# A change to a kernel

A Trainium2 kernel in raw Bass. Each change is traced through the code before it is run; then its result is given, and at the end why.

## The inputs

From the reference program:

~~~python
kernel_name = 'mk_cond_seq_d1_seqx_r4_b30a02'
~~~

The reference program's inputs, by name, type and shape:

~~~text
x: float32 [2, 1024, 256]
cond_1024: float32 [2, 256]
L0_cond_norm1_w: float32 [256]
L0_cond_film1_w: float32 [256, 512]
L0_cond_film1_b: float32 [512]
L0_cond_q_w: float32 [256, 256]
L0_cond_q_b: float32 [256]
L0_cond_k_w: float32 [256, 256]
L0_cond_k_b: float32 [256]
L0_cond_v_w: float32 [256, 256]
L0_cond_v_b: float32 [256]
L0_cond_proj_w: float32 [256, 256]
L0_cond_proj_b: float32 [256]
L0_cond_norm2_w: float32 [256]
L0_cond_film2_w: float32 [256, 512]
L0_cond_film2_b: float32 [512]
L0_cond_mlp_w1: float32 [256, 1024]
L0_cond_mlp_b1: float32 [1024]
L0_cond_mlp_w2: float32 [1024, 256]
L0_cond_mlp_b2: float32 [256]
~~~

## The kernel

This version passes the check below. Parts that the changes do not touch are left out, as marked.

~~~python
from contextlib import ExitStack
import concourse.bass as bass
from concourse import mybir
F32 = mybir.dt.float32
F32R = mybir.dt.float32r
ALU = mybir.AluOpType
ACT = mybir.ActivationFunctionType
AX_X = mybir.AxisListType.X
ds = bass.ds
P = 128
HI, LO = 0, 1
PASSES = [(LO, HI), (HI, LO), (HI, HI)]
EPS = 1e-6
NORM, FB, VB, B1 = (0, 8), (2, 10), 6, 14
NVEC = 22
def film_block_kernel(nc, x, vectors, rows, qk_weights, vp_weights, k_w, film1_wT, film2_wT, out_bias,
                      mlp_w1, mlp_w2, out):
    B, N, D = x.shape
    H = mlp_w1.shape[2]
    DT = D // P
    HT = H // P
    KT = N // P
    TILES = B * KT
    GT = 4
    GW = GT * P
    GROUPS = TILES // GT
    SCALE = float(D) ** -0.5
    LAG = 4
    EARLY = 4
    Q = 32
    QT = P // Q
    VW = D + 2
    assert (B, D, GROUPS, TILES % 2, GW) == (2, 256, 4, 0, 512)
    KW = D + 2
    ctx = ExitStack()
    with ctx:
        def sb(name, shape, dt=F32):
            return ctx.enter_context(nc.sbuf_tensor(name, shape, dt))
        def sem(name):
            return ctx.enter_context(nc.semaphore(name))
        psum = ctx.enter_context(nc.psum_tensor("psum", [P, 8, 512], F32))
        x_rows = sb("x_rows", [P, TILES, D])
        hT = sb("hT", [P, 2, DT, B * N], F32R)
        G_all = sb("G_all", [P, TILES, 2, DT, P], F32R)
        V_all = sb("V_all", [P, TILES, 2, D], F32R)
# ... lines 46 to 51 left out
        keys_first = sb("keys_first", [P, 2, QT, KT, Q])
        crossing = nc.dram_tensor("crossing", [TILES, P, N], F32)
        rows_crossing = nc.dram_tensor("rows_crossing", [GROUPS, P, GT * D], F32)
        xn = sb("xn", [P, GT, D])
        h_full = sb("h_full", [P, DT, GW])
        ident = sb("ident", [P, P])
        vcol = sb("vcol", [P, NVEC])
        add_row = sb("add_row", [P, 2, D])
        coef = sb("coef", [P, 2, B, 2 * DT])
        film_sum = sb("film_sum", [P, 2, B, 2 * DT])
        small = sb("small", [P, 8])
        sumsq = sb("sumsq", [P, 2 * TILES])
        meansq = sb("meansq", [P, 2 * TILES])
# ... lines 65 to 71 left out
        at = [0]
        def weight(width):
            part = raw[:, at[0]:at[0] + DT * width]
            at[0] += DT * width
            return part.rearrange("p (t n) -> p t n", t=DT)
        qk_raw, wvT, wp = weight(D + KW), weight(D), weight(D)
        wqT, wkT = qk_raw[:, :, 0:D], qk_raw[:, :, D:]
        QK_END, VP_END = DT * (D + KW), at[0]
        film_wT = [weight(2 * D).rearrange("p t n -> p (t n)").rearrange("p (k d) -> p k d", d=D) for _ in range(2)]
        cond_rows = [keys_first[:, 0, :, :, :].rearrange("p a k n -> p (a k n)")[:, 0:B * D].rearrange(
            "p (r n) -> p r n", n=D), xn[:, 0:B, :]]
        turned = [turned_even[:, :], raw[:, VP_END:VP_END + N]]
        w1_raw, w2_raw = raw[:, 0:DT * H], raw[:, 0:HT * D]
        turned_rows = raw[:, 0:GT * D]
        columns_first = raw[:, GT * D:2 * GT * D].rearrange("p (a d j n) -> p a d j n", a=QT, d=DT, j=GT)
        flat_probs = probs[:, :, :].rearrange("p a n -> p (a n)")
        bv_wide = flat_probs[:, 0:DT * P].rearrange("p (t n) -> p t n", t=DT)
        wk = flat_probs[:, 256:256 + DT * D].rearrange("p (t n) -> p t n", t=DT)
        bias_rows = flat_probs[:, 768:768 + 2 * D].rearrange("p (r n) -> p r n", n=D)
        gelu_full = flat_probs[:, 0:1024].rearrange("p (a n) -> p a n", a=2)
        gelu = G_all[:, :, :, :, :].rearrange("p t a d n -> p (t a d n)").rearrange(
            "p (m a n) -> p m a n", m=HT, a=2)
# ... lines 94 to 98 left out
        w2_parts = w2[:, :, :, :].rearrange("p t a n -> p a t n")
        def bank(i, w=512):
            return psum[:, i, 0:w]
        vec_in, wvp_in, rows_in, w1_in = map(sem, ("vec_in", "wvp_in", "rows_in", "w1_in"))
        w2_in = [sem(f"w2_in{n}") for n in range(4)]
        wqk_in = [sem(f"wqk_in{e}") for e in range(DT)]
        film_in = [sem("film1_in"), sem("film2_in")]
# ... lines 106 to 110 left out
        half_added = sem("half_added")
        rows_turned, rows_out, columns_in = sem("rows_turned"), sem("rows_out"), sem("columns_in")
        zeroed, ident_ready, ones_ready = sem("zeroed"), sem("ident_ready"), sem("ones_ready")
        k_in, wide_in, film_sums = sem("k_in"), sem("wide_in"), sem("film_sums")
        shift_ready, coef_ready = sem("shift_ready"), sem("coef_ready")
        qk_done, qk_hi, qk_ready = sem("qk_done"), sem("qk_hi"), sem("qk_ready")
        vp_done, vp_hi, vp_ready = sem("vp_done"), sem("vp_hi"), sem("vp_ready")
        bias_ready = sem("bias_ready")
        wide_ready, addrow_done, addrow_ready = sem("wide_ready"), sem("addrow_done"), sem("addrow_ready")
# ... lines 120 to 122 left out
        xT_done, h_done, h_hi, h_ready = sem("xT_done"), sem("h_done"), sem("h_hi"), sem("h_ready")
        G_done, G_hi, G_ready = sem("G_done"), sem("G_hi"), sem("G_ready")
        V_done, V_hi, V_ready = sem("V_done"), sem("V_hi"), sem("V_ready")
# ... lines 126 to 130 left out
        key_terms, bias2_added, bias_scaled = map(sem, ("key_terms", "bias2_added", "bias_scaled"))
# ... lines 132 to 137 left out
        def _(sp):
            def load(dst, src, done):
                sp.dma_start(dst, src).then_inc(done, 16)
            def load_x(g):
                b, t = divmod(g * GT, KT)
                load(x_rows[:, g * GT:(g + 1) * GT, :], x_v[:, b, t:t + GT, :], x_in[g])
            load(x_rows[:, 0:GT // 2, :], x_v[:, 0, 0:GT // 2, :], x_half_in)
            load(x_rows[:, GT // 2:GT, :], x_v[:, 0, GT // 2:GT, :], x_in[0])
            for e in range(DT):
                load(qk_raw[:, e, :], qk_weights[:, e, :], wqk_in[e])
            load(vcol[:, :], vectors, vec_in)
            load(cond_rows[0], rows[0:B, :].partition_broadcast(P), wide_in)
            load(film_wT[0], film1_wT, film_in[0])
            load(raw[:, QK_END:VP_END], vp_weights, wvp_in)
            load_x(1)
            load(wk, k_w, k_in)
            load(bias_rows[:, :, :], rows[B:B + 2, :].partition_broadcast(P), k_in)
            load(add_row[:, :, :], out_bias.partition_broadcast(P), rows_in)
            load_x(2)
            load_x(3)
            load(film_wT[1], film2_wT, film_in[1])
            sp.wait_ge(addrow_done, 1)
            load(w1_raw.rearrange("p (t n) -> p t n", t=DT), mlp_w1, w1_in)
            sp.wait_ge(coef_ready, B)
            sp.wait_ge(xT_done, GROUPS)
            load(cond_rows[1], rows[0:B, :].partition_broadcast(P), wide_in)
            for t in range(TILES):
                if 5 <= t < 9:
                    sp.wait_ge(mlp_ready, t - 4)
                    load(w2_raw[:, (t - 5) * 512:(t - 4) * 512].rearrange("p (t n) -> p t n", n=D),
                         mlp_w2[:, (t - 5) * 2:(t - 4) * 2, :], w2_in[t - 5])
                sp.wait_ge(turned_out[t % 2], 16 * (t // 2 + 1))
                if t >= 2:
                    sp.wait_ge(probsT_ready, t - 1)
                for q in range(QT):
                    sp.dma_start(
# ... lines 174 to 176 left out
            def cross_rows(g):
                sp.wait_ge(rows_turned, g)
                sp.dma_start(rows_crossing[g, :, :], turned_rows).then_inc(rows_out, 16)
                sp.wait_ge(rows_out, 16 * g)
                sp.wait_ge(h_done, DT * (GROUPS + g))
                for q in range(QT):
                    sp.dma_start(
                        columns_first[q * Q:(q + 1) * Q, :, :, :, :].rearrange("p a d j n -> p a (d j n)"),
                        rows_crossing[g, :, q * GT * DT * Q:(q + 1) * GT * DT * Q].rearrange("(a p) n -> p a n", p=Q),
                    ).then_inc(columns_in, 16)
            def store_rows(g):
                b, first = divmod(g * GT, KT)
                for j, end in ((0, 2), (2, 3), (3, 4)) if g == GROUPS - 1 else ((0, 2), (2, 4)):
                    sp.wait_ge(rows_done, TILES + g * GT + end)
                    sp.dma_start(out_v[:, b, first + j:first + end, :],
                                 x_rows[:, g * GT + j:g * GT + end, :]).then_inc(stored, 16)
# ... lines 193 to 196 left out
            for g in range(1, GROUPS):
                store_rows(g)
            sp.wait_ge(stored, 16 * (TILES // 2 + 1))
        @block.gpsimd
        def _(pool):
            pool.memset(ident[:, :], 0.0).then_inc(zeroed, 1)
            pool.memset(power[:, :], -0.5).then_inc(ones_ready, 1)
            pool.wait_ge(zeroed, 1)
            pool.affine_select(out=ident[:, :], in_=ident[:, :], compare_op=ALU.not_equal, fill=1.0,
                               base=0, pattern=[[-1, P]], channel_multiplier=1).then_inc(ident_ready, 1)
            pool.wait_ge(ones_ready, 1)
            def inverse_rms(n):
                cols = ds(n * GT, GT)
                pool.wait_ge(sq_done, n + 1)
                if n < GROUPS:
                    pool.wait_ge(dve_sq_done, n + 1)
                pool.tensor_scalar(meansq[:, cols], sumsq[:, cols], 1.0 / D, EPS, ALU.mult, ALU.add
                                   ).then_inc(mean_done, 1)
                pool.wait_ge(mean_done, n + 1)
                pool.tensor_tensor(rstd[:, cols], meansq[:, cols], power[:, :], ALU.pow).then_inc(rstd_done, 1)
            def high_columns(n, g):
                for d in range(DT):
                    pool.wait_ge(h_done, n * DT + d + 1)
                    pool.tensor_scalar(hT[:, HI, d, g * GW:(g + 1) * GW], h_full[:, d, :], 1.0, 0.0, ALU.mult, ALU.add
                                       ).then_inc(h_hi, 1)
            def normed_rows(n, tiles):
                pool.wait_ge(rstd_done, n + 1)
                for j in tiles:
                    t = n * GT + j
                    pool.tensor_scalar(xn[:, j, :], x_rows[:, t, :], rstd[:, t:t + 1], 0.0, ALU.mult, ALU.add
                                       ).then_inc(xn_done, 1)
            inverse_rms(0)
            normed_rows(0, range(GT // 2, GT))
            pool.wait_ge(vec_in, 16)
            pool.wait_ge(ident_ready, 1)
            for d in range(DT):
                pool.tensor_scalar(bv_wide[:, d, :], ident[:, :], 0.0, vcol[:, VB + d:VB + d + 1], ALU.mult, ALU.add
                                   ).then_inc(wide_ready, 1)
            for g in range(1, GROUPS):
                if g > 2:
                    inverse_rms(g)
                high_columns(g - 1, g - 1)
                if g <= 2:
                    inverse_rms(g)
                pool.wait_ge(xT_done, g)
                normed_rows(g, range(GT if g > 1 else GT - 1))
            high_columns(GROUPS - 1, GROUPS - 1)
            def split_weights(src, dst, chunk, first):
                pool.tensor_scalar(dst[:, HI], src, 1.0, 0.0, ALU.mult, ALU.add).then_inc(mlp_hi, 1)
                pool.wait_ge(mlp_hi, first + chunk + 1)
                pool.tensor_tensor(dst[:, LO], src, dst[:, HI].bitcast(F32), ALU.subtract).then_inc(mlp_ready, 1)
            def split_w1(chunk):
                s = slice(chunk * 512, chunk * 512 + 512)
                split_weights(w1_raw[:, s], w1_flat[:, :, s], chunk, 0)
            def split_w2(chunk):
                tiles = slice(2 * chunk, 2 * chunk + 2)
                split_weights(w2_raw.rearrange("p (t n) -> p t n", n=D)[:, tiles, :], w2_parts[:, :, tiles, :], chunk, 4)
            def second_bias(t):
                row = x_rows[:, ds(t, 1), :].rearrange("p t n -> p (t n)")
                pool.tensor_tensor(row, row, add_row[:, 1, :], ALU.add).then_inc(bias2_added, 1)
            pool.wait_ge(addrow_ready, 1)
            pool.wait_ge(xn_done, TILES)
# ... lines 259 to 286 left out
        def _(act):
            def squares(g, tiles=GT):
                act.wait_ge(x_in[g] if g > 0 else x_half_in, 16)
                for j in range(tiles):
                    t = g * GT + j
                    last = act.activation(V_all[:, t, 0, :], x_rows[:, t, :], ACT.Square,
                                          accum_out=sumsq[:, t:t + 1])
                last.then_inc(sq_done, 1)
            def columns(n, which, b, first=0):
                act.wait_ge(xT_done, n + 1)
                for d in range(DT):
                    act.activation(h_full[:, d, :], bank(first + d), ACT.Identity, bias=coef[:, which, b, DT + d],
                                   scale=coef[:, which, b, d]).then_inc(h_done, 1)
            def high_G(g):
                for d in range(DT):
                    act.wait_ge(G_done, DT * g + d + 1)
                    act.activation(G_all[:, g * GT:(g + 1) * GT, HI, d, :],
                                   bank(2 + d).rearrange("p (t n) -> p t n", t=GT), ACT.Identity,
                                   bias=small[:, d:d + 1]).then_inc(G_hi, 1)
            def high_V(g, tiles=range(GT)):
                for j in tiles:
                    act.wait_ge(V_done, GT * g + j + 1)
                    act.copy(V_all[:, g * GT + j, HI, :], bank(4 + j, D)).then_inc(V_hi, 1)
            squares(0, GT // 2)
            for i in range(DT):
                act.wait_ge(qk_done, i + 1)
                act.activation(qk_w[:, HI, i, :], bank(4 + i, D), ACT.Copy, scale=SCALE).then_inc(qk_hi, 1)
                act.activation(vp_w[:, HI, i, D:VW], bank(4 + i)[:, D:VW], ACT.Copy, scale=SCALE).then_inc(qk_hi, 1)
            act.wait_ge(coef_ready, 1)
            columns(0, 0, slice(0, 1))
            squares(1, GT // 2)
            act.wait_ge(vp_done, 1)
            act.copy(vp_w[:, HI, :, 0:D], bank(6).rearrange("p (t n) -> p t n", t=DT)).then_inc(vp_hi, 1)
            squares(2, GT // 2)
            act.wait_ge(bias_scaled, 1)
            high_G(0)
            for g in range(1, GROUPS):
                act.wait_ge(h_ready, DT * g)
                act.wait_ge(coef_ready, g // 2 + 1)
                columns(g, 0, slice(g // 2, g // 2 + 1))
                high_V(g - 1)
# ... lines 328 to 330 left out
            def exp(t):
                parity = t % 2
                act.wait_ge(exp_bias_ready, t + 1)
                if t >= 2:
                    act.wait_ge(blocks_turned, t - 1)
                act.activation(probs[:, parity, :], psum[:, 2 * parity:2 * parity + 2, :].rearrange("p a n -> p (a n)"),
                               ACT.Exp, bias=exp_bias[:, t:t + 1], scale=1.0,
                               accum_out=row_sum[:, t:t + 1]).then_inc(exp_done, 1)
            def crossed_hi(t):
                act.wait_ge(keys_in[t % 2], 16 * QT * (t // 2 + 1))
                if t == 0:
                    act.wait_ge(V_done, TILES)
                if t >= 2:
                    act.wait_ge(attn_done, t - 1)
                act.copy(probsT[:, t % 2, HI, :, :].rearrange("p k (a n) -> p k a n", n=Q),
                         keys_first[:, t % 2, :, :, :].rearrange("p a k n -> p k a n")).then_inc(probsT_hi, 1)
            def store_turned(t):
                act.wait_ge(blocks_turned, t + 1)
                act.dma_start(crossing[t, :, :], turned[t % 2]).then_inc(turned_out[t % 2], 16)
            def squares_after(g, tiles=range(GT), place=lambda j: xn[:, j, :]):
                act.wait_ge(rows_done, g * GT + GT)
                if g <= 1:
# ... lines 353 to 407 left out
            def mlp(g):
                for m in range(0 if g else EARLY, HT):
                    gelu_tile(g, m, g > 0)
                    if m == 5 and g + 1 < GROUPS:
                        columns_after(g + 1)
                    if m == 6 and g + 2 < GROUPS:
                        squares_after(g + 2)
            for g in range(GROUPS):
                mlp(g)
        @block.vector
        def _(dve):
            def film_products(f, b, place, parts=range(2 * DT)):
                for k in parts:
                    dve.tensor_tensor_reduce(place(b * 2 * DT + k), film_wT[f][:, k, :], cond_rows[f][:, b, :], 1.0, 0.0,
                                             ALU.mult, ALU.add, film_sum[:, f, b, k:k + 1]).then_inc(film_sums, 1)
            def coefficients(f, b):
                n = f * B + b + 1
                dve.wait_ge(film_sums, 2 * DT * n)
                if n == 1:
                    dve.wait_ge(vec_in, 16)
                dve.tensor_tensor(coef[:, f, b, :], film_sum[:, f, b, :], vcol[:, FB[f]:FB[f] + 2 * DT], ALU.add
                                  ).then_inc(shift_ready, 1)
                dve.wait_ge(shift_ready, n)
                dve.scalar_tensor_tensor(out=coef[:, f, b, 0:DT], in0=coef[:, f, b, 0:DT], scalar=1.0,
                                         in1=vcol[:, NORM[f]:NORM[f] + DT], op0=ALU.add, op1=ALU.mult
                                         ).then_inc(coef_ready, 1)
            def normed_rows(n, t, tiles=range(GT)):
                dve.wait_ge(rstd_done, n + 1)
                for j in tiles:
                    dve.tensor_scalar(xn[:, j, :], x_rows[:, ds(t + j, 1), :].rearrange("p t n -> p (t n)"),
                                      rstd[:, ds(n * GT + j, 1)], None, ALU.mult).then_inc(xn_done, 1)
            def turn_rows(g):
                dve.wait_ge(xn_done, TILES + GT * (g + 1))
                dve.wait_ge(mlp_ready, 8)
                if g > 1:
                    dve.wait_ge(rows_out, 16 * (g - 1))
                dve.transpose(turned_rows.rearrange("p (q d j n) -> p d j q n", q=QT, d=DT, j=GT),
                              xn[:, :, :].rearrange("p j (d q n) -> p d j q n", d=DT, q=QT)).then_inc(rows_turned, 1)
            def squares(g):
                dve.wait_ge(x_in[g], 16)
                for t in range(g * GT + GT // 2, (g + 1) * GT):
                    last = dve.tensor_tensor_reduce(V_all[:, t, 0, :], x_rows[:, t, :], x_rows[:, t, :], 1.0, 0.0,
                                                    ALU.mult, ALU.add, sumsq[:, t:t + 1])
                last.then_inc(dve_sq_done, 1)
            def low_columns(n, tokens, parts=range(DT)):
                for d in parts:
                    dve.wait_ge(h_hi, n * DT + (d + 1))
                    dve.tensor_tensor(hT[:, LO, d, tokens], h_full[:, d, :], hT[:, HI, d, tokens].bitcast(F32),
                                      ALU.subtract).then_inc(h_ready, 1)
            def g_place(part):
                return lambda n: G_all[:, n, part, :, :].rearrange("p t n -> p (t n)")
            squares(0)
            normed_rows(0, 0, range(GT // 2))
            dve.wait_ge(wide_in, 16)
            dve.wait_ge(film_in[0], 16)
            film_products(0, 0, g_place(LO))
            coefficients(0, 0)
            for i in range(DT):
                dve.wait_ge(qk_hi, 2 * i + 2)
                for w, cols in ((qk_w[:, :, i, :], slice(0, D)), (vp_w[:, :, i, D:VW], slice(D, VW))):
                    dve.scalar_tensor_tensor(out=w[:, LO, :], in0=bank(4 + i)[:, cols], scalar=SCALE,
                                             in1=w[:, HI, :].bitcast(F32), op0=ALU.mult, op1=ALU.subtract
                                             ).then_inc(qk_ready, 1)
            squares(1)
            low_columns(0, slice(0, GW))
            dve.wait_ge(k_in, 32)
            bq, bk = bias_rows[:, 0, :], bias_rows[:, 1, :]
            for n, (a, b) in enumerate([(wk[:, j, :], bq) for j in range(DT)] + [(bk, bq)]):
                dve.tensor_tensor_reduce(g_place(HI)(n), a, b, 1.0, 0.0,
                                         ALU.mult, ALU.add, small[:, n:n + 1]).then_inc(bias_ready, 1)
            dve.wait_ge(vp_hi, 1)
            dve.tensor_tensor(vp_w[:, LO, :, 0:D], bank(6).rearrange("p (t n) -> p t n", t=DT),
                              vp_w[:, HI, :, 0:D].bitcast(F32), ALU.subtract).then_inc(vp_ready, 1)
            dve.wait_ge(xT_done, 1)
            normed_rows(1, GT, range(GT - 1, GT))
            dve.wait_ge(addrow_done, 1)
            dve.wait_ge(rows_in, 16)
            dve.tensor_tensor(add_row[:, 0, :], bank(7, D), add_row[:, 0, :], ALU.add).then_inc(addrow_ready, 1)
            dve.wait_ge(bias_ready, DT + 1)
            dve.tensor_scalar(small[:, 0:DT + 1], small[:, 0:DT + 1], SCALE, None, ALU.mult).then_inc(bias_scaled, 1)
            dve.wait_ge(bias_scaled, 1)
            def low_G(g):
                for d in range(DT):
                    dve.wait_ge(G_hi, DT * g + d + 1)
                    dve.scalar_tensor_tensor(out=G_all[:, g * GT:(g + 1) * GT, LO, d, :],
                                             in0=bank(2 + d).rearrange("p (t n) -> p t n", t=GT),
                                             scalar=small[:, d:d + 1],
                                             in1=G_all[:, g * GT:(g + 1) * GT, HI, d, :].bitcast(F32),
                                             op0=ALU.add, op1=ALU.subtract).then_inc(G_ready, 1)
            def low_V(g, tiles=range(GT)):
                for j in tiles:
                    t = g * GT + j
                    dve.wait_ge(V_hi, t + 1)
                    dve.tensor_tensor(V_all[:, t, LO, :], bank(4 + j, D), V_all[:, t, HI, :].bitcast(F32),
                                      ALU.subtract).then_inc(V_ready, 1)
            def group_terms(g):
                dve.tensor_scalar(key_term[:, g * GT:(g + 1) * GT], psum[:, 4:8, D:D + 1].rearrange("p a n -> p (a n)"),
                                  small[:, 2:3], None, ALU.add).then_inc(key_terms, 1)
            def late_place(n):
                return V_all[:, TILES - GT + n % GT, LO, :]
            film_products(0, 1, late_place)
            coefficients(0, 1)
            squares(2)
            low_G(0)
            for g in range(1, GROUPS):
                low_columns(g, slice(g * GW, (g + 1) * GW))
                low_V(g - 1)
                group_terms(g - 1)
                if g == 1:
                    squares(3)
                low_G(g)
            def row_maximum(t):
                col, parity = slice(t, t + 1), t % 2
                dve.wait_ge(scores_done, t + 1)
                dve.reduce_max(row_max[:, col], psum[:, 2 * parity:2 * parity + 2, :].rearrange("p a n -> p (a n)"),
                               AX_X, negate=True).then_inc(max_done, 1)
                dve.wait_ge(max_done, t + 1)
                dve.tensor_scalar(exp_bias[:, col], row_max[:, col], key_term[:, col], key_term[:, col],
                                  ALU.subtract, ALU.add).then_inc(exp_bias_ready, 1)
            def turn_blocks(t):
                dve.wait_ge(exp_done, t + 1)
                if t >= 2:
                    dve.wait_ge(turned_out[t % 2], 16 * (t // 2))
                dve.transpose(turned[t % 2].rearrange("p (q k n) -> p k q n", q=QT, k=KT),
                              probs[:, t % 2, :].rearrange("p (k q n) -> p k q n", k=KT, q=QT)
                              ).then_inc(blocks_turned, 1)
            def crossed_lo(t):
                dve.wait_ge(probsT_hi, t + 1)
                hi, lo = (probsT[:, t % 2, part, :, :].rearrange("p k (a n) -> p k a n", n=Q) for part in (HI, LO))
                dve.tensor_tensor(lo, keys_first[:, t % 2, :, :, :].rearrange("p a k n -> p k a n"),
                                  hi.bitcast(F32), ALU.subtract).then_inc(probsT_ready, 1)
            def add_attention(t):
                col = slice(t, t + 1)
                dve.wait_ge(attn_done, t + 1)
                dve.reciprocal(row_inv[:, col], row_sum[:, col]).then_inc(inv_done, 1)
                dve.wait_ge(inv_done, t + 1)
                dve.wait_ge(residual_ready, t + 1)
                dve.scalar_tensor_tensor(out=x_rows[:, t, :], in0=bank(6 + t % 2, D), scalar=row_inv[:, col],
                                         in1=x_rows[:, t, :], op0=ALU.mult, op1=ALU.add).then_inc(rows_done, 1)
            for t in range(TILES):
                if 2 <= t < LAG:
# ... lines 549 to 561 left out
                    turn_blocks(t)
                if t >= LAG:
                    add_attention(t - LAG)
                if LAG <= t < LAG + 2 * DT * B:
                    b, k = divmod(t - LAG, 2 * DT)
                    if t == LAG:
                        dve.wait_ge(film_in[1], 16)
                        dve.wait_ge(wide_in, 32)
                    film_products(1, b, lambda n: h_full[:, 0, 0:D], (k,))
                    if k == 2 * DT - 1:
                        coefficients(1, b)
                if t in (TILES - 5, TILES - 4):
                    normed_rows(GROUPS, 0, range(2) if t == TILES - 5 else range(2, GT))
# ... lines 575 to 582 left out
            def gelu_low(g, m):
                n = g * HT + m
                dve.wait_ge(gelu_done, n * 2 + 2)
                dve.tensor_tensor(gelu[:, m, LO, :], gelu_full[:, m % 2, :], gelu[:, m, HI, :].bitcast(F32),
                                  ALU.subtract).then_inc(gelu_ready, 1)
# ... lines 588 to 596 left out
            def finished_rows(g):
                for j in range(GT):
                    dve.wait_ge(mlp_done, g * GT + (j + 1))
                    dve.wait_ge(bias2_added, g * GT + (j + 1))
                    row = x_rows[:, g * GT + j, :]
                    if g < GROUPS - 1:
                        dve.tensor_tensor(row, bank(4 + j)[:, D:2 * D], row, ALU.add).then_inc(half_added, 1)
                        dve.wait_ge(half_added, g * GT + (j + 1))
                    dve.tensor_tensor(row, bank(4 + j, D), row, ALU.add).then_inc(rows_done, 1)
            def mlp(g):
                for m in range(0 if g else EARLY, HT):
                    gelu_low(g, m)
                    if m == 0 and g + 1 < GROUPS:
                        turn_rows(g + 1)
                    if m == 0:
                        finished_rows(g - 1)
                    if m == 6 and g + 1 < GROUPS:
                        low_columns(g + (GROUPS + 1), slice(g * GW + GW, g * GW + 2 * GW))
                    if m == HT - 1 and g + 2 < GROUPS:
                        normed_rows(g + (GROUPS + 2), g * GT + 2 * GT)
# ... lines 617 to 620 left out
        def _(pe):
            def transpose_rows(n, first=0):
                pe.wait_ge(xn_done, n * GT + GT)
                for d in range(DT):
                    for j in range(GT):
                        last = pe.transpose(bank(first + d)[:, j * P:(j + 1) * P], xn[:, j, d * P:(d + 1) * P], ident[:, :])
                last.then_inc(xT_done, 1)
            def split_matmul(dst, stationary, moving, tiles):
                n = len(tiles) * len(PASSES)
                for a, b in PASSES:
                    for k in tiles:
                        n -= 1
                        last = pe.matmul(dst, stationary(a, k), moving(b, k),
                                         start=(n == len(tiles) * len(PASSES) - 1), stop=(n == 0))
                return last
            def project_g(g):
                if g > 0:
                    pe.wait_ge(G_ready, DT * g)
                s = slice(g * GW, (g + 1) * GW)
                pe.wait_ge(h_hi, DT * (g + 1))
                for j in range(DT):
                    for k in range(DT):
                        pe.matmul(bank(2 + j), qk_w[:, LO, k, j * P:(j + 1) * P], hT[:, HI, k, s],
                                  start=(k == 0), stop=False)
                pe.wait_ge(h_ready, DT * (g + 1))
                for j in range(DT):
                    for part in (LO, HI):
                        for k in range(DT):
                            last = pe.matmul(bank(2 + j), qk_w[:, HI, k, j * P:(j + 1) * P], hT[:, part, k, s],
                                             start=False, stop=(part == HI and k == DT - 1))
                    last.then_inc(G_done, 1)
            def project_v(g, tiles=range(GT)):
                for j in tiles:
                    if g > 0:
                        pe.wait_ge(V_ready, GT * (g - 1) + j + 1)
                        if j == 0:
                            pe.wait_ge(key_terms, g)
                    t = g * GT + j
                    split_matmul(bank(4 + j, VW), lambda a, k: hT[:, a, k, t * P:(t + 1) * P],
                                 lambda b, k: vp_w[:, b, k, :], range(DT)).then_inc(V_done, 1)
            for e in range(DT):
                pe.wait_ge(wqk_in[e], 16)
                for i in range(DT):
                    last = pe.matmul(bank(4 + i, KW), wqT[:, e, i * P:(i + 1) * P], wkT[:, e, :],
                                     start=(e == 0), stop=(e == DT - 1))
                    if e == DT - 1:
                        last.then_inc(qk_done, 1)
            pe.wait_ge(ident_ready, 1)
            transpose_rows(0)
            pe.wait_ge(wvp_in, 16)
            for i in range(DT):
                for e in range(DT):
                    last = pe.matmul(bank(6)[:, i * D:(i + 1) * D], wvT[:, e, i * P:(i + 1) * P], wp[:, e, :],
                                     start=(e == 0), stop=(e == DT - 1))
            last.then_inc(vp_done, 1)
            pe.wait_ge(wide_ready, DT)
            for e in range(DT):
                last = pe.matmul(bank(7, D), bv_wide[:, e, :], wp[:, e, :], start=(e == 0), stop=(e == DT - 1))
            last.then_inc(addrow_done, 1)
            def scores(t):
                if t >= 2:
                    pe.wait_ge(exp_done, t - 1)
                for half in range(2):
                    keys = slice(t // KT * N + half * 512, t // KT * N + half * 512 + 512)
                    last = split_matmul(bank(2 * (t % 2) + half), lambda a, k: G_all[:, t, a, k, :],
                                        lambda s, k: hT[:, s, k, keys], range(DT))
                last.then_inc(scores_done, 1)
            def attention(t):
                pe.wait_ge(probsT_ready, t + 1)
                if t == 0:
                    pe.wait_ge(key_terms, GROUPS)
                    pe.wait_ge(V_ready, TILES)
                if t >= 2:
                    pe.wait_ge(rows_done, t - 1)
                n = 0
                for k in range(KT):
                    for a, s in PASSES:
                        last = pe.matmul(bank(6 + t % 2, D), probsT[:, t % 2, a, k, :], V_all[:, t // KT * KT + k, s, :],
                                         start=(n == 0), stop=(n == KT * len(PASSES) - 1))
                        n += 1
                last.then_inc(attn_done, 1)
            pe.wait_ge(qk_ready, 2 * DT)
            for g in range(GROUPS):
                project_g(g)
                if g + 1 < GROUPS:
                    pe.wait_ge(h_done, DT * (g + 1))
                    transpose_rows(g + 1)
                else:
# ... lines 709 to 719 left out
            project_v(GROUPS - 1, range(2, GT))
            for t in range(3, TILES):
                scores(t)
                if t >= LAG:
                    attention(t - LAG)
                if t == TILES - 3:
                    transpose_rows(GROUPS, 4)
            def hidden(g, m, before=True):
                n = g * HT + m
                if before:
                    pe.wait_ge(gelu_done, n * 2 - 2)
                split_matmul(bank(2 + m % 2), lambda a, k: w1[:, a, k, m * P:(m + 1) * P],
                             lambda b, k: hT[:, b, k, ds(g * GW, GW)], range(DT)).then_inc(hidden_done, 1)
            def project_hidden(g, m, before=True):
                pe.wait_ge(gelu_ready, g * HT + (m + 1))
                for j in range(GT):
# ... lines 736 to 749 left out
                    if m == HT - 1:
                        last.then_inc(mlp_done, 1)
            def mlp(g, before):
                for m in range(HT):
                    if before or m >= EARLY:
                        if m == 0:
                            pe.wait_ge(h_ready, g * DT + DT * (GROUPS + 1))
                        hidden(g, m)
                    if m >= 2:
                        project_hidden(g, m - 2, before)
                    elif before:
                        project_hidden(g - 1, HT - 2 + m)
# ... lines 762 to 776 left out
def laid_out(x, cond_1024, **w):
    import numpy as np
    w = {k.removeprefix("L0_cond_"): np.asarray(v) for k, v in w.items()}
    def by_partition(a):
        return np.ascontiguousarray(a.reshape(-1, P, a.shape[1]).transpose(1, 0, 2))
    def side_by_side(*arrays):
        return np.ascontiguousarray(np.concatenate([by_partition(a).reshape(P, -1) for a in arrays], axis=1))
    wk_bk = np.concatenate([w["k_w"].T, w["k_b"].reshape(-1, 1), w["k_b"].reshape(-1, 1)], axis=1)
    vectors = [w[n] for n in ("norm1_w", "film1_b", "v_b", "norm2_w", "film2_b", "mlp_b1")]
    vectors = np.concatenate([v.reshape(-1, P) for v in vectors], axis=0)
    return {
        "x": np.ascontiguousarray(x),
        "vectors": np.ascontiguousarray(vectors.T),
        "rows": np.concatenate([np.asarray(cond_1024), w["q_b"][None], w["k_b"][None]], axis=0),
        "qk_weights": by_partition(np.concatenate([w["q_w"].T, wk_bk], axis=1)),
        "vp_weights": side_by_side(w["v_w"].T, w["proj_w"]),
        "k_w": by_partition(w["k_w"]),
        "film1_wT": by_partition(w["film1_w"].T),
        "film2_wT": by_partition(w["film2_w"].T),
        "out_bias": np.stack([w["proj_b"], w["mlp_b2"]]),
        "mlp_w1": by_partition(w["mlp_w1"]),
        "mlp_w2": by_partition(w["mlp_w2"]),
    }
def kernel(**inputs):
# ... lines 801 to 805 left out
    for name, a in laid_out(**inputs).items():
        arrays[f"in_{name}_dram"] = a
        args.append(nc.dram_tensor(f"in_{name}_dram", a.shape, _mybir.dt.from_np(a.dtype), kind="ExternalInput").ap())
    shape = arrays["in_x_dram"].shape
    args.append(nc.dram_tensor("out_0_dram", shape, _mybir.dt.float32, kind="ExternalOutput").ap())
# ... lines 811 to 814 left out
~~~

## The check

Each version is built for the chip and then run in the instruction-level simulator with its race detector on. The run must end, and the outputs must be finite and agree with the reference within bounds. A version can fail by a data race, a semaphore race, a deadlock, NaN or inf, wrong values, a read of memory that it has not written, or a refusal by the build. The simulator fills memory that was never written with NaN and refuses most reads of bytes that still belong to an earlier tile.

## Change 1, to the kernel above

~~~diff
--- before.py
+++ after.py
@@ -12,8 +12,10 @@
 PASSES = [(LO, HI), (HI, LO), (HI, HI)]
 EPS = 1e-6
 NORM, FB, VB, B1 = (0, 8), (2, 10), 6, 14
-NVEC = 22
-def film_block_kernel(nc, x, vectors, rows, qk_weights, vp_weights, k_w, film1_wT, film2_wT, out_bias,
+COND, QB, KB = 22, 26, 28
+NVEC = 30
+FILM_BANK, BIAS_AT = (3, 7), 384
+def film_block_kernel(nc, x, vectors, qk_weights, vp_weights, film1_w, film2_w, out_bias,
                       mlp_w1, mlp_w2, out):
     B, N, D = x.shape
     H = mlp_w1.shape[2]
@@ -27,6 +29,7 @@
     SCALE = float(D) ** -0.5
     LAG = 4
     EARLY = 4
+    WARM = 24
     Q = 32
     QT = P // Q
     VW = D + 2
@@ -58,7 +61,7 @@
         vcol = sb("vcol", [P, NVEC])
         add_row = sb("add_row", [P, 2, D])
         coef = sb("coef", [P, 2, B, 2 * DT])
-        film_sum = sb("film_sum", [P, 2, B, 2 * DT])
+        bias_pair = sb("bias_pair", [P, DT])
         small = sb("small", [P, 8])
         sumsq = sb("sumsq", [P, 2 * TILES])
         meansq = sb("meansq", [P, 2 * TILES])
@@ -77,17 +80,14 @@
         qk_raw, wvT, wp = weight(D + KW), weight(D), weight(D)
         wqT, wkT = qk_raw[:, :, 0:D], qk_raw[:, :, D:]
         QK_END, VP_END = DT * (D + KW), at[0]
-        film_wT = [weight(2 * D).rearrange("p t n -> p (t n)").rearrange("p (k d) -> p k d", d=D) for _ in range(2)]
-        cond_rows = [keys_first[:, 0, :, :, :].rearrange("p a k n -> p (a k n)")[:, 0:B * D].rearrange(
-            "p (r n) -> p r n", n=D), xn[:, 0:B, :]]
+        film_w = [weight(2 * D) for _ in range(2)]
         turned = [turned_even[:, :], raw[:, VP_END:VP_END + N]]
         w1_raw, w2_raw = raw[:, 0:DT * H], raw[:, 0:HT * D]
         turned_rows = raw[:, 0:GT * D]
         columns_first = raw[:, GT * D:2 * GT * D].rearrange("p (a d j n) -> p a d j n", a=QT, d=DT, j=GT)
         flat_probs = probs[:, :, :].rearrange("p a n -> p (a n)")
         bv_wide = flat_probs[:, 0:DT * P].rearrange("p (t n) -> p t n", t=DT)
-        wk = flat_probs[:, 256:256 + DT * D].rearrange("p (t n) -> p t n", t=DT)
-        bias_rows = flat_probs[:, 768:768 + 2 * D].rearrange("p (r n) -> p r n", n=D)
+        ones = flat_probs[:, 256:256 + P]
         gelu_full = flat_probs[:, 0:1024].rearrange("p (a n) -> p a n", a=2)
         gelu = G_all[:, :, :, :, :].rearrange("p t a d n -> p (t a d n)").rearrange(
             "p (m a n) -> p m a n", m=HT, a=2)
@@ -111,7 +111,7 @@
         half_added = sem("half_added")
         rows_turned, rows_out, columns_in = sem("rows_turned"), sem("rows_out"), sem("columns_in")
         zeroed, ident_ready, ones_ready = sem("zeroed"), sem("ident_ready"), sem("ones_ready")
-        k_in, wide_in, film_sums = sem("k_in"), sem("wide_in"), sem("film_sums")
+        ones_set, film_done, bias_paired = sem("ones_set"), sem("film_done"), sem("bias_paired")
         shift_ready, coef_ready = sem("shift_ready"), sem("coef_ready")
         qk_done, qk_hi, qk_ready = sem("qk_done"), sem("qk_hi"), sem("qk_ready")
         vp_done, vp_hi, vp_ready = sem("vp_done"), sem("vp_hi"), sem("vp_ready")
@@ -143,24 +143,18 @@
                 load(x_rows[:, g * GT:(g + 1) * GT, :], x_v[:, b, t:t + GT, :], x_in[g])
             load(x_rows[:, 0:GT // 2, :], x_v[:, 0, 0:GT // 2, :], x_half_in)
             load(x_rows[:, GT // 2:GT, :], x_v[:, 0, GT // 2:GT, :], x_in[0])
+            load(vcol[:, :], vectors, vec_in)
+            load(film_w[0], film1_w, film_in[0])
             for e in range(DT):
                 load(qk_raw[:, e, :], qk_weights[:, e, :], wqk_in[e])
-            load(vcol[:, :], vectors, vec_in)
-            load(cond_rows[0], rows[0:B, :].partition_broadcast(P), wide_in)
-            load(film_wT[0], film1_wT, film_in[0])
+            load_x(1)
             load(raw[:, QK_END:VP_END], vp_weights, wvp_in)
-            load_x(1)
-            load(wk, k_w, k_in)
-            load(bias_rows[:, :, :], rows[B:B + 2, :].partition_broadcast(P), k_in)
+            load_x(2)
             load(add_row[:, :, :], out_bias.partition_broadcast(P), rows_in)
-            load_x(2)
             load_x(3)
-            load(film_wT[1], film2_wT, film_in[1])
+            load(film_w[1], film2_w, film_in[1])
             sp.wait_ge(addrow_done, 1)
             load(w1_raw.rearrange("p (t n) -> p t n", t=DT), mlp_w1, w1_in)
-            sp.wait_ge(coef_ready, B)
-            sp.wait_ge(xT_done, GROUPS)
-            load(cond_rows[1], rows[0:B, :].partition_broadcast(P), wide_in)
             for t in range(TILES):
                 if 5 <= t < 9:
                     sp.wait_ge(mlp_ready, t - 4)
@@ -204,6 +198,7 @@
             pool.wait_ge(zeroed, 1)
             pool.affine_select(out=ident[:, :], in_=ident[:, :], compare_op=ALU.not_equal, fill=1.0,
                                base=0, pattern=[[-1, P]], channel_multiplier=1).then_inc(ident_ready, 1)
+            pool.memset(ones, 1.0).then_inc(ones_set, 1)
             pool.wait_ge(ones_ready, 1)
             def inverse_rms(n):
                 cols = ds(n * GT, GT)
@@ -239,7 +234,7 @@
                 if g <= 2:
                     inverse_rms(g)
                 pool.wait_ge(xT_done, g)
-                normed_rows(g, range(GT if g > 1 else GT - 1))
+                normed_rows(g, range(GT if g > 2 else GT // 2))
             high_columns(GROUPS - 1, GROUPS - 1)
             def split_weights(src, dst, chunk, first):
                 pool.tensor_scalar(dst[:, HI], src, 1.0, 0.0, ALU.mult, ALU.add).then_inc(mlp_hi, 1)
@@ -308,13 +303,13 @@
                     act.wait_ge(V_done, GT * g + j + 1)
                     act.copy(V_all[:, g * GT + j, HI, :], bank(4 + j, D)).then_inc(V_hi, 1)
             squares(0, GT // 2)
+            act.wait_ge(coef_ready, 1)
+            columns(0, 0, slice(0, 1))
             for i in range(DT):
                 act.wait_ge(qk_done, i + 1)
                 act.activation(qk_w[:, HI, i, :], bank(4 + i, D), ACT.Copy, scale=SCALE).then_inc(qk_hi, 1)
                 act.activation(vp_w[:, HI, i, D:VW], bank(4 + i)[:, D:VW], ACT.Copy, scale=SCALE).then_inc(qk_hi, 1)
-            act.wait_ge(coef_ready, 1)
-            columns(0, 0, slice(0, 1))
-            squares(1, GT // 2)
+            squares(1, 1)
             act.wait_ge(vp_done, 1)
             act.copy(vp_w[:, HI, :, 0:D], bank(6).rearrange("p (t n) -> p t n", t=DT)).then_inc(vp_hi, 1)
             squares(2, GT // 2)
@@ -416,16 +411,11 @@
                 mlp(g)
         @block.vector
         def _(dve):
-            def film_products(f, b, place, parts=range(2 * DT)):
-                for k in parts:
-                    dve.tensor_tensor_reduce(place(b * 2 * DT + k), film_wT[f][:, k, :], cond_rows[f][:, b, :], 1.0, 0.0,
-                                             ALU.mult, ALU.add, film_sum[:, f, b, k:k + 1]).then_inc(film_sums, 1)
             def coefficients(f, b):
                 n = f * B + b + 1
-                dve.wait_ge(film_sums, 2 * DT * n)
-                if n == 1:
-                    dve.wait_ge(vec_in, 16)
-                dve.tensor_tensor(coef[:, f, b, :], film_sum[:, f, b, :], vcol[:, FB[f]:FB[f] + 2 * DT], ALU.add
+                dve.wait_ge(film_done, f + 1)
+                sums = bank(FILM_BANK[f], 2 * DT * B).rearrange("p (m r) -> p r m", r=B)
+                dve.tensor_tensor(coef[:, f, b, :], sums[:, b, :], vcol[:, FB[f]:FB[f] + 2 * DT], ALU.add
                                   ).then_inc(shift_ready, 1)
                 dve.wait_ge(shift_ready, n)
                 dve.scalar_tensor_tensor(out=coef[:, f, b, 0:DT], in0=coef[:, f, b, 0:DT], scalar=1.0,
@@ -443,9 +433,9 @@
                     dve.wait_ge(rows_out, 16 * (g - 1))
                 dve.transpose(turned_rows.rearrange("p (q d j n) -> p d j q n", q=QT, d=DT, j=GT),
                               xn[:, :, :].rearrange("p j (d q n) -> p d j q n", d=DT, q=QT)).then_inc(rows_turned, 1)
-            def squares(g):
+            def squares(g, first=GT // 2):
                 dve.wait_ge(x_in[g], 16)
-                for t in range(g * GT + GT // 2, (g + 1) * GT):
+                for t in range(g * GT + first, (g + 1) * GT):
                     last = dve.tensor_tensor_reduce(V_all[:, t, 0, :], x_rows[:, t, :], x_rows[:, t, :], 1.0, 0.0,
                                                     ALU.mult, ALU.add, sumsq[:, t:t + 1])
                 last.then_inc(dve_sq_done, 1)
@@ -454,37 +444,32 @@
                     dve.wait_ge(h_hi, n * DT + (d + 1))
                     dve.tensor_tensor(hT[:, LO, d, tokens], h_full[:, d, :], hT[:, HI, d, tokens].bitcast(F32),
                                       ALU.subtract).then_inc(h_ready, 1)
-            def g_place(part):
-                return lambda n: G_all[:, n, part, :, :].rearrange("p t n -> p (t n)")
             squares(0)
             normed_rows(0, 0, range(GT // 2))
-            dve.wait_ge(wide_in, 16)
-            dve.wait_ge(film_in[0], 16)
-            film_products(0, 0, g_place(LO))
+            dve.wait_ge(vec_in, 16)
+            dve.tensor_tensor(bias_pair[:, :], vcol[:, QB:QB + DT], vcol[:, KB:KB + DT], ALU.mult).then_inc(bias_paired, 1)
             coefficients(0, 0)
+            coefficients(0, 1)
+            squares(1, 1)
             for i in range(DT):
                 dve.wait_ge(qk_hi, 2 * i + 2)
                 for w, cols in ((qk_w[:, :, i, :], slice(0, D)), (vp_w[:, :, i, D:VW], slice(D, VW))):
                     dve.scalar_tensor_tensor(out=w[:, LO, :], in0=bank(4 + i)[:, cols], scalar=SCALE,
                                              in1=w[:, HI, :].bitcast(F32), op0=ALU.mult, op1=ALU.subtract
                                              ).then_inc(qk_ready, 1)
-            squares(1)
             low_columns(0, slice(0, GW))
-            dve.wait_ge(k_in, 32)
-            bq, bk = bias_rows[:, 0, :], bias_rows[:, 1, :]
-            for n, (a, b) in enumerate([(wk[:, j, :], bq) for j in range(DT)] + [(bk, bq)]):
-                dve.tensor_tensor_reduce(g_place(HI)(n), a, b, 1.0, 0.0,
-                                         ALU.mult, ALU.add, small[:, n:n + 1]).then_inc(bias_ready, 1)
+            dve.wait_ge(bias_ready, 1)
+            dve.tensor_scalar(small[:, 0:DT + 1], psum[:, 7, BIAS_AT:BIAS_AT + DT + 1], SCALE, None, ALU.mult
+                              ).then_inc(bias_scaled, 1)
+            dve.wait_ge(xT_done, 1)
+            normed_rows(1, GT, range(GT // 2, GT))
             dve.wait_ge(vp_hi, 1)
             dve.tensor_tensor(vp_w[:, LO, :, 0:D], bank(6).rearrange("p (t n) -> p t n", t=DT),
                               vp_w[:, HI, :, 0:D].bitcast(F32), ALU.subtract).then_inc(vp_ready, 1)
-            dve.wait_ge(xT_done, 1)
-            normed_rows(1, GT, range(GT - 1, GT))
+            squares(2)
             dve.wait_ge(addrow_done, 1)
             dve.wait_ge(rows_in, 16)
             dve.tensor_tensor(add_row[:, 0, :], bank(7, D), add_row[:, 0, :], ALU.add).then_inc(addrow_ready, 1)
-            dve.wait_ge(bias_ready, DT + 1)
-            dve.tensor_scalar(small[:, 0:DT + 1], small[:, 0:DT + 1], SCALE, None, ALU.mult).then_inc(bias_scaled, 1)
             dve.wait_ge(bias_scaled, 1)
             def low_G(g):
                 for d in range(DT):
@@ -503,17 +488,14 @@
             def group_terms(g):
                 dve.tensor_scalar(key_term[:, g * GT:(g + 1) * GT], psum[:, 4:8, D:D + 1].rearrange("p a n -> p (a n)"),
                                   small[:, 2:3], None, ALU.add).then_inc(key_terms, 1)
-            def late_place(n):
-                return V_all[:, TILES - GT + n % GT, LO, :]
-            film_products(0, 1, late_place)
-            coefficients(0, 1)
-            squares(2)
             low_G(0)
             for g in range(1, GROUPS):
                 low_columns(g, slice(g * GW, (g + 1) * GW))
                 low_V(g - 1)
                 group_terms(g - 1)
                 if g == 1:
+                    dve.wait_ge(xT_done, 2)
+                    normed_rows(2, 2 * GT, range(GT // 2, GT))
                     squares(3)
                 low_G(g)
             def row_maximum(t):
@@ -562,13 +544,8 @@
                     turn_blocks(t)
                 if t >= LAG:
                     add_attention(t - LAG)
-                if LAG <= t < LAG + 2 * DT * B:
-                    b, k = divmod(t - LAG, 2 * DT)
-                    if t == LAG:
-                        dve.wait_ge(film_in[1], 16)
-                        dve.wait_ge(wide_in, 32)
-                    film_products(1, b, lambda n: h_full[:, 0, 0:D], (k,))
-                    if k == 2 * DT - 1:
+                if t == LAG:
+                    for b in range(B):
                         coefficients(1, b)
                 if t in (TILES - 5, TILES - 4):
                     normed_rows(GROUPS, 0, range(2) if t == TILES - 5 else range(2, GT))
@@ -658,7 +635,14 @@
                     t = g * GT + j
                     split_matmul(bank(4 + j, VW), lambda a, k: hT[:, a, k, t * P:(t + 1) * P],
                                  lambda b, k: vp_w[:, b, k, :], range(DT)).then_inc(V_done, 1)
-            for e in range(DT):
+            def film(f):
+                pe.wait_ge(film_in[f], 16)
+                for m in range(2 * DT):
+                    for k in range(DT):
+                        last = pe.matmul(bank(FILM_BANK[f])[:, m * B:(m + 1) * B], film_w[f][:, k, m * P:(m + 1) * P],
+                                         vcol[:, COND + k * B:COND + (k + 1) * B], start=(k == 0), stop=(k == DT - 1))
+                last.then_inc(film_done, 1)
+            def query_key(e):
                 pe.wait_ge(wqk_in[e], 16)
                 for i in range(DT):
                     last = pe.matmul(bank(4 + i, KW), wqT[:, e, i * P:(i + 1) * P], wkT[:, e, :],
@@ -666,17 +650,27 @@
                     if e == DT - 1:
                         last.then_inc(qk_done, 1)
             pe.wait_ge(ident_ready, 1)
+            for n in range(WARM):
+                pe.transpose(bank(n % 2)[:, 0:P], ident[:, :], ident[:, :])
+            pe.wait_ge(vec_in, 16)
+            film(0)
+            query_key(0)
             transpose_rows(0)
+            query_key(1)
             pe.wait_ge(wvp_in, 16)
             for i in range(DT):
                 for e in range(DT):
                     last = pe.matmul(bank(6)[:, i * D:(i + 1) * D], wvT[:, e, i * P:(i + 1) * P], wp[:, e, :],
                                      start=(e == 0), stop=(e == DT - 1))
             last.then_inc(vp_done, 1)
-            pe.wait_ge(wide_ready, DT)
-            for e in range(DT):
-                last = pe.matmul(bank(7, D), bv_wide[:, e, :], wp[:, e, :], start=(e == 0), stop=(e == DT - 1))
-            last.then_inc(addrow_done, 1)
+            pe.wait_ge(bias_paired, 1)
+            pe.wait_ge(ones_set, 1)
+            for j in range(DT + 1):
+                for e in range(DT):
+                    kw, qb = ((wkT[:, e, j * P:(j + 1) * P], vcol[:, QB + e:QB + e + 1]) if j < DT else
+                              (ones, bias_pair[:, e:e + 1]))
+                    last = pe.matmul(psum[:, 7, BIAS_AT + j:BIAS_AT + j + 1], kw, qb, start=(e == 0), stop=(e == DT - 1))
+            last.then_inc(bias_ready, 1)
             def scores(t):
                 if t >= 2:
                     pe.wait_ge(exp_done, t - 1)
@@ -702,6 +696,12 @@
             pe.wait_ge(qk_ready, 2 * DT)
             for g in range(GROUPS):
                 project_g(g)
+                if g == 0:
+                    pe.wait_ge(wide_ready, DT)
+                    pe.wait_ge(bias_scaled, 1)
+                    for e in range(DT):
+                        last = pe.matmul(bank(7, D), bv_wide[:, e, :], wp[:, e, :], start=(e == 0), stop=(e == DT - 1))
+                    last.then_inc(addrow_done, 1)
                 if g + 1 < GROUPS:
                     pe.wait_ge(h_done, DT * (g + 1))
                     transpose_rows(g + 1)
@@ -720,6 +720,10 @@
             project_v(GROUPS - 1, range(2, GT))
             for t in range(3, TILES):
                 scores(t)
+                if t == LAG:
+                    film(1)
+                if t == LAG + 1:
+                    pe.wait_ge(coef_ready, 2 * B)
                 if t >= LAG:
                     attention(t - LAG)
                 if t == TILES - 3:
@@ -783,16 +787,15 @@
         return np.ascontiguousarray(np.concatenate([by_partition(a).reshape(P, -1) for a in arrays], axis=1))
     wk_bk = np.concatenate([w["k_w"].T, w["k_b"].reshape(-1, 1), w["k_b"].reshape(-1, 1)], axis=1)
     vectors = [w[n] for n in ("norm1_w", "film1_b", "v_b", "norm2_w", "film2_b", "mlp_b1")]
-    vectors = np.concatenate([v.reshape(-1, P) for v in vectors], axis=0)
+    cond_by_tile = np.asarray(cond_1024).reshape(2, -1, P).transpose(1, 0, 2)
+    vectors = np.concatenate([v.reshape(-1, P) for v in vectors + [cond_by_tile, w["q_b"], w["k_b"]]], axis=0)
     return {
         "x": np.ascontiguousarray(x),
         "vectors": np.ascontiguousarray(vectors.T),
-        "rows": np.concatenate([np.asarray(cond_1024), w["q_b"][None], w["k_b"][None]], axis=0),
         "qk_weights": by_partition(np.concatenate([w["q_w"].T, wk_bk], axis=1)),
         "vp_weights": side_by_side(w["v_w"].T, w["proj_w"]),
-        "k_w": by_partition(w["k_w"]),
-        "film1_wT": by_partition(w["film1_w"].T),
-        "film2_wT": by_partition(w["film2_w"].T),
+        "film1_w": by_partition(w["film1_w"]),
+        "film2_w": by_partition(w["film2_w"]),
         "out_bias": np.stack([w["proj_b"], w["mlp_b2"]]),
         "mlp_w1": by_partition(w["mlp_w1"]),
         "mlp_w2": by_partition(w["mlp_w2"]),
~~~

### Trace

1. Hunks in order.
 - Constants: `NVEC` 22→30; `FILM_BANK, BIAS_AT = (3, 7), 384`; `rows` and `k_w` dropped from the arguments.
 - `film_sum` goes and `bias_pair` comes; `film_w` takes the raw space of `film_wT`; `cond_rows`, `wk`, `bias_rows` go; `ones` is probs 256:384.
 - Semaphores `k_in`, `wide_in`, `film_sums` become `ones_set`, `film_done`, `bias_paired`.
 - SP: loads reordered, two waits and the second cond load removed.
 - Pool: memset of `ones`; fewer rows normed for groups 1 and 2.
 - ACT: `columns(0)` before the qk copies; one square for group 1.
 - DVE: coefficients from PSUM; bias terms from bank 7; squares and norms moved.
 - PE: warm-up into banks 0/1, film(0) in bank 3, bias in bank 7, addrow after `project_g(0)`, film(1) in bank 7 at t=4.
 - Host layout: `vectors` widened.

2. Is `vcol` indexed as packed? Rows are 2+4+2+2+4+8=22, then cond 4 (22..25, row k*2+r), q_b 26,27 and k_b 28,29. These match `COND, QB, KB` and 30 columns.

3. Is the film product right? `film_w[:, k, m*P:]` holds rows k*128+p, so column m*2+r holds output m, condition r. `"p (m r) -> p r m"` picks four m per b, matching the four bias columns. Each m group finishes before the next `start`, so clearing the bank's bits does no harm; the Trainium skill says the bits, not the data, are cleared.

4. Bias: `wkT[p,e,c]` = k_w[c, e*128+p], so the matmul with q_b gives the old sums; j=2 uses `ones` with q_b*k_b and gives the scalar on every partition. `pe.wait_ge(ones_set, 1)` and `pe.wait_ge(bias_paired, 1)` cover its operands, and the wvp and qk loads were waited for earlier on PE.

5. Raw space: qk ends at 1028, vp at 2052, film_w[0] at 3076, film_w[1] at 4100. `w1_raw` ends at 2048 and its load waits `addrow_done`, after every PE read of wk and wp. `turned[1]` (2052..3076) covers only film_w[0], consumed by film(0). film_w[1] survives to t=4.

6. Bank 3: can `project_g(0)` overwrite film(0) before coefficients(0,1) reads it? PE waits `qk_ready, 2 * DT`; DVE issues those increments after both coefficients calls, each with its own `shift_ready` wait. Ordered.

7. Bank 7 early: bias columns 384..386 are read by DVE into `small`, then `bias_scaled`; PE waits `bias_scaled, 1` before addrow. DVE reads addrow before low_G(0). What holds `project_v(0)` j=3 off bank 7 lies in left-out lines; any wait there on `addrow_ready` or `G_ready` still follows that read.

8. Deadlock in the first phase? PE: film(0), query_key(0), transpose_rows(0) (xn_done 4: two from DVE, two from Pool), query_key(1), vp, bias. ACT needs coef_ready 1 and xT_done 1, then qk_done. DVE needs film_done 1, then qk_hi. DVE's `addrow_done` wait follows low_columns(0), vp_ready and bias_scaled, which are what PE needs to reach addrow. No cycle.

9. Norm counts: group 1 is Pool 0,1 and DVE 2,3; group 2 likewise, with DVE after `xT_done, 2`; group 3 is Pool 4. Totals are 8, 12, 16. Both writers wait on the transposes that read the old xn. Squares: ACT tile 4, DVE tiles 5..7; `sq_done` and `dve_sq_done` still count one per group.

10. Removed waits: `vec_in` is now before `bias_pair`; `wide_in` and the SP waits guarded buffers no longer loaded. `exp` overwrites `ones` only after later PE scores.

11. film(1): who last used bank 7? `project_v(GROUPS - 1, range(2, GT))` writes tile 15 at bank 4+3=7, columns 0:258. Its readers are ACT `high_V`, DVE `low_V`, and `group_terms(3)`, reading `psum[:, 4:8, D:D + 1]`. film(1) writes bank 7 columns 0:8.

12. What does PE wait for before that write? Order: project_v tiles 14,15; scores(3) with exp_done≥2; scores(4) with exp_done≥3; film(1) with only `film_in[1]`; then attention(0). The waits `key_terms, GROUPS` and `V_ready, TILES` stand inside `attention(0)`, after film(1).

13. Does exp_done≥3 imply them? It means exp(0..2). exp(2) waits exp_bias_ready 3 and blocks_turned 1. row_maximum(2) needs key_term of tile 2 only, which is group 0, so group_terms(3) is not a data dependence. Within DVE's tile loop, the block `if 2 <= t < LAG:` runs at t=2 and t=3; its body is left out. The last group's low_V and group_terms do not appear in the printed loop over groups 0..2, so they sit in such left-out lines; two trips fit two tiles each, likely with 14,15 after `row_maximum(2)`. `turn_blocks(t)` in trip t waits exp_done t+1, so exp(2) does not depend on trip 3. On that reading, tile 15's low_V and group_terms(3) are unordered with film(1).

14. Could it still be closed? It could, for instance if the left-out body puts tile 15 and the key terms into t=2 before row_maximum(2). The explicit waits in attention(0), at the same PE trip, suggest scores(4) does not imply them. In time, scores(4) is 24 matmuls of 512 columns, so the reads probably end first and values may be right; but the Trainium skill warns that PSUM must be guarded by bank and quadrant through semaphores.

15. Other side of film(1): attention(1) writes bank 7 after `coef_ready, 2 * B` (4 increments), and DVE supplies the last two at t=4 after add_attention(0). attention(0) uses bank 6. Closed, no cycle.

16. Weighing: layout, arithmetic, first-phase ordering and operands hold. The open place is film(1) entering bank 7 ahead of the waits that release it from the last V group. It rests partly on left-out DVE lines, so a pass stays possible; the forecast is an unordered PSUM access between PE's film(1) and the DVE reads of bank 7.

Verdict before the run: it fails with a data race (chance of passing: 36 in 100).

### Result

The version failed with a data race.

~~~text
PsumBankConflict: PSUM bank conflict (core 0): PE WRITE(psum) and the earlier DVE READ(psum) both use PSUM bank 7, partitions 0-31, and nothing orders them: the earlier instruction is DVE instruction #80 and engine PE is only synchronized with DVE instructions through #77.
Prior Instruction I-912 : DVE TensorScalarPtr out=[dt.float32@key_term_set+12:[[16, 128], [1, 4]]] in=[dt.float32@psum_set+2304:[[4096, 128], [512, 4]], dt.float32@small_set+2:[[8, 128], [1, 1]]] op0=AluOpType.add reverse0=False op1=AluOpType.bypass reverse1=False apply_transpose=False is_tensor_scalar_addr=False is_scalar_tensor_tensor=False is_tensor_tensor_scan=False negate_second_output=False  update:S[key_terms]++1
Current Instruction I-1649 :  PE Matmult wait:S[film2_in]>=16 out=[dt.float32@psum_set+3584:[[4096, 128], [1, 2]]] in=[dt.float32@vcol_set+22:[[30, 128], [1, 2]], dt.float32@raw_set+3076:[[4100, 128], [1, 128]]] start_tensor_calc=True stop_tensor_calc=False tile_size=(128, 128) tile_position=(0, 0) 
  Fil
~~~

## Trying a fix

Steps 11 and 12 found this fault. I-1649, writing `psum_set+3584` from `raw_set+3076`, is `film(1)` opening bank 7; I-912, writing `key_term_set+12`, is `group_terms(3)`, DVE #80, while PE knows DVE only through #77. The waits in `attention(0)` come too late.

~~~diff
--- before.py
+++ after.py
@@ -722,4 +722,6 @@
                 scores(t)
                 if t == LAG:
+                    pe.wait_ge(key_terms, GROUPS)
+                    pe.wait_ge(V_ready, TILES)
                     film(1)
                 if t == LAG + 1:
~~~

`key_terms` reaching 4 covers I-912, and `V_ready` reaching 16 covers `low_V` and, through `V_hi`, ACT's copy of tile 15. `attention(0)` already demands both counts right after `film(1)`, and neither appears to depend on `film_done`, so no new cycle is expected. Behind the film, `coef_ready, 2 * B` guards `attention(1)`. The remaining risk is a second fault later on, such as a left-out reader of the second coefficients. Chance of passing: 88 in 100.

The patched version passed the check.

The run confirms the order before `film(1)`; the patched version was not run on a chip. The patch cures the fault and gives up only `film(1)` starting before those counts; `attention(0)` waits for them anyway. The forecast's "neither appears to depend on `film_done`" is too broad: DVE's `coefficients(0, 0)` waits for `film_done` 1 before any key terms. Only count 2, from `film(1)`, would close a cycle. The run names no second fault.

## Why change 1 failed

Before the change the next writer of bank 7 here was `attention(1)`, already behind the waits in `attention(0)`. The deciding rule is the message's: one bank, the same partitions, nothing between them. The Trainium skill's PSUM page says overlapping accesses of one bank and quadrant raise `PSUM_COLLISION` even at different columns, so the hazard is real. Whether they would meet in time on a chip is not run.

The trace in hindsight. The verdict's data race was right. Steps 11 and 12 decided it, and both hold. Step 14's "scores(4) is 24 matmuls" is false: two halves, three passes and two tiles give 12. Step 8 also lists `vp_ready` among what PE needs to reach the `addrow` matmuls; no PE wait printed before them names it, and the verdict does not rest on it. Step 13's placement, "two trips fit two tiles each", rested on left-out DVE lines. The result settles the doubt in step 14 about the key terms: PE had no order behind them. The `low_V` half of the suspicion is not named by the message and is only likely.

To carry over. When a new matmul borrows a PSUM bank between existing stages, list the other engines' last accesses of the bank and check that each is ordered before the new write, by a wait of the writing engine or through another engine. A wait inside a later call on the same queue does not order them.
